# A change to a kernel

A Trainium2 kernel in raw Bass. Each change is traced through the code before it is run; then its result is given, and at the end why.

## The inputs

From the reference program:

~~~python
kernel_name = 'mk_xattn_ffn_d2_seqx_r8_58e187'
~~~

The reference program's inputs, by name, type and shape:

~~~text
x: float32 [32, 64, 256]
ctx_1024: float32 [32, 64, 128]
L0_xattn_Wq: float32 [256, 256]
L0_xattn_bq: float32 [256]
L0_xattn_Wk: float32 [128, 256]
L0_xattn_bk: float32 [256]
L0_xattn_Wv: float32 [128, 256]
L0_xattn_bv: float32 [256]
L0_xattn_Wkv_dca: float32 [128, 512]
L0_xattn_bkv_dca: float32 [512]
L0_xattn_qn_w: float32 [16]
L0_xattn_qn_b: float32 [16]
L0_xattn_kn_w: float32 [16]
L0_xattn_kn_b: float32 [16]
L0_xattn_kn_dca_w: float32 [16]
L0_xattn_kn_dca_b: float32 [16]
L0_xattn_Wo: float32 [256, 256]
L0_xattn_bo: float32 [256]
L0_ffn_gate_w: float32 [256, 768]
L0_ffn_up_w: float32 [256, 768]
L0_ffn_down_w: float32 [768, 256]
L0_ffn_gate_scale: float32 [768]
L0_ffn_up_scale: float32 [768]
L0_ffn_down_scale: float32 [256]
L1_xattn_Wq: float32 [256, 2048]
L1_xattn_Wk: float32 [128, 2048]
L1_xattn_Wv: float32 [128, 2048]
L1_xattn_Wo: float32 [2048, 256]
L1_xattn_gq: float32 [128]
L1_xattn_gk: float32 [128]
L1_ffn_w_gating: float32 [2, 256, 1024]
L1_ffn_w_linear: float32 [1024, 256]
~~~

## The kernel

This version passes the check below. Parts that the changes do not touch are left out, as marked.

~~~python
from contextlib import ExitStack
import numpy as np
import concourse.bass as bass
from concourse import mybir
F32 = mybir.dt.float32
F32R = mybir.dt.float32r
BF16 = mybir.dt.bfloat16
U32 = mybir.dt.uint32
U16 = mybir.dt.uint16
ALU = mybir.AluOpType
ACT = mybir.ActivationFunctionType
AX = mybir.AxisListType
P = 128
B, S, D, CD = 32, 64, 256, 128
ROWS = B * S
NT = ROWS // P
KD = D // P
PER = P // S
H = 16
LN_EPS = 1e-5
# ... lines 21 to 29 left out
J0 = I0 // P
GT = 4
GR = GT * P
NG = NT // GT
DH = 128
RMS_EPS = 1e-5
SCALE1 = DH ** -0.5
HC = 4
NC = H // HC
I1 = 1024
J1 = I1 // P
W0_COLS = KD * 2 * I0 + J0 * D
W1_COLS = KD * H * DH + H * DH
# ... lines 43 to 48 stand in the diff
RSQRT_MAGIC = float(0x5F3759DF)
def after(eng, sem, count):
    if isinstance(count, int) and count <= 0:
        return
    eng.wait_ge(sem, count)
def run_steps(eng, first, loop_first, loop_last, last, unroll, step):
    for i in range(first, loop_first):
        step(i, i % unroll)
    with eng.Fori(loop_first, loop_last - unroll + 1, unroll) as reg:
        for k in range(unroll):
            step(reg + k, (loop_first + k) % unroll)
    for i in range(loop_last, last):
        step(i, i % unroll)
def run_units(eng, step, tile):
# ... lines 63 to 85 left out
def live(i, n):
    return not isinstance(i, int) or 0 <= i < n
def build(nc, A, out):
    x_dram = A["x"].rearrange("b s d -> (b s) d").rearrange("(t p) d -> p t d", p=P)
    out_dram = out.rearrange("b s d -> (b s) d").rearrange("(t p) d -> p t d", p=P)
    ctx_rows = A["ctx_1024"].rearrange("b s d -> (b s) d")
    ctx_dram = ctx_rows.rearrange("(t p) d -> t p d", p=P)
    dup_dram = ctx_rows.rearrange("(t two s) d -> t s two d", two=PER, s=S)
    root = ExitStack()
    with root:
        def sb(stack, name, shape, dt=F32):
            return stack.enter_context(nc.sbuf_tensor(name, shape, dt))
        def sem(name):
            return root.enter_context(nc.semaphore(name))
        bank = [root.enter_context(nc.psum_tensor(f"bank{k}", [P, 512], F32)) for k in range(8)]
        x_sb = sb(root, "x_sb", [P, NT, D])
        ident = sb(root, "ident", [P, P])
        ones_col = sb(root, "ones_col", [P, 1])
        three_half = sb(root, "three_half", [P, 1])
# ... lines 105 to 112 stand in the diff
        down_sc = sb(root, "down_sc", [P, D])
        gq_gk = sb(root, "gq_gk", [P, 2])
        w2 = sb(root, "w2", [P, W2_COLS], BF16)
        w2_gu = w2[:, 0:KD * 2 * I1].rearrange("p (k s n) -> p k s n", k=KD, s=2)
        w2_down = w2[:, KD * 2 * I1:W2_COLS].rearrange("p (j n) -> p j n", j=J1)
# ... lines 118 to 121 left out
        w1_hi = sb(root, "w1_hi", [P, W1_COLS], F32R)
        w1_lo = sb(root, "w1_lo", [P, W1_COLS], F32R)
        w1_q = [w[:, 0:KD * H * DH].rearrange("p (k n) -> p k n", k=KD) for w in (w1_hi, w1_lo)]
        w1_k = [w[:, KD * H * DH:W1_COLS] for w in (w1_hi, w1_lo)]
# ... lines 126 to 131 left out
        c_xhat = sb(root, "c_xhat", [P, 2, D])
# ... lines 133 to 164 left out
        oT = sb(sa, "oT", [P, KD, P])
        sa.close()
        xT_hi = sb(root, "xT_hi", [P, KD, ROWS], F32R)
        xT_lo = sb(root, "xT_lo", [P, KD, ROWS], F32R)
        sf = ExitStack()
# ... lines 170 to 175 stand in the diff
        hid_lo = sb(sf, "hid_lo", [P, 2, GR], F32R)
        y_tmp = sb(sf, "y_tmp", [P, 2, D])
        sf.close()
# ... lines 179 to 186 stand in the diff
        c_ctx = sb(sc, "c_ctx", [P, 2, CD])
        c_dup = sb(sc, "c_dup", [P, 2, PER, CD])
        c_dup_hi = sb(sc, "c_dup_hi", [P, 2, PER, CD], F32R)
        c_dup_lo = sb(sc, "c_dup_lo", [P, 2, PER, CD], F32R)
        c_cT_hi = sb(sc, "c_cT_hi", [P, 2, P], F32R)
# ... lines 192 to 195 left out
        k_sq = sb(sc, "k_sq", [P, HC, DH])
        k_sc = sb(sc, "k_sc", [P, 2, HC, DH])
# ... lines 198 to 226 left out
        x_in, w_in, bias_in = sem("x_in"), sem("w_in"), sem("bias_in")
# ... lines 228 to 230 left out
        rs = sem("row_rstd_steps")
# ... lines 232 to 244 left out
        o_done, o_evac, y_done = sem("o_done"), sem("o_evac"), sem("y_done")
        x_biased, x_updated = sem("x_biased"), sem("x_updated")
        stored = sem("stored")
        cent_ready, sum_ready, max_ready, shifted = sem("cent_ready"), sem("sum_ready"), sem("max_ready"), sem("shifted")
        row_steps = sem("row_steps")
# ... lines 250 to 256 stand in the diff
        f_scaled, f_updated = sem("f_scaled"), sem("f_updated")
        w2_magic, w2_added, w2_ready = sem("w2_magic"), sem("w2_added"), sem("w2_ready")
        wvo_in, g_in = sem("wvo_in"), sem("g_in")
        wvT_done, wvT_ready, m_done, m_hi_ready, m_lo_ready = sem("wvT_done"), sem("wvT_ready"), sem("m_done"), sem("m_hi_ready"), sem("m_lo_ready")
        c_ctx_in = [sem("c_ctx_in0"), sem("c_ctx_in1")]
        c_dup_in = [sem("c_dup_in0"), sem("c_dup_in1")]
        g_ready, sums_set = sem("g_ready"), sem("sums_set")
        c_xhat_ready, cxT_done, cxT_hi, cxT_lo = sem("c_xhat_ready"), sem("cxT_done"), sem("cxT_hi"), sem("cxT_lo")
# ... lines 265 to 282 left out
        d_rounded_y, d_updated = sem("d_rounded_y"), sem("d_updated")
        k_bank = (bank[1], bank[7])
        block = root.enter_context(nc.Block())
        A_FIRST, A_LOOP0, A_LOOP1, A_LAST = -1, 5, NT - 1, NT + 3
# ... lines 287 to 299 stand in the diff
                eng.wait_ge(done, base + n + 1)
                eng.tensor_tensor(tmp, tmp, half, ALU.mult).then_inc(done, 1)
                eng.wait_ge(done, base + n + 2)
                eng.tensor_tensor(tmp, three_half[:, :].to_broadcast(tmp.shape), tmp, ALU.subtract).then_inc(done, 1)
                eng.wait_ge(done, base + n + 3)
                eng.tensor_tensor(y, y, tmp, ALU.mult).then_inc(done, 1)
        def first_guess(eng, done, base, half, var_sum, scale, eps, y):
            eng.tensor_scalar(half, var_sum, scale * 0.5, eps * 0.5, ALU.mult, ALU.add).then_inc(done, 1)
            eng.tensor_scalar(y, var_sum, scale, eps, ALU.mult, ALU.add).then_inc(done, 1)
            eng.wait_ge(done, base + 2)
# ... lines 310 to 315 stand in the diff
            else:
                bits, exponent = U16, 0x7F80
# ... lines 318 to 334 stand in the diff
            sp.dma_start(wraw[:, 0:D], A["L0_xattn_Wk"]).then_inc(w_in, 16)
            sp.dma_start(wraw[:, D:2 * D], A["L0_xattn_Wv"]).then_inc(w_in, 16)
            sp.dma_start(wraw[:, 2 * D:4 * D], A["L0_xattn_Wkv_dca"]).then_inc(w_in, 16)
            sp.dma_start(wraw[:, 4 * D:6 * D].rearrange("p (k n) -> p k n", k=KD),
                         A["L0_xattn_Wq"].rearrange("(k p) n -> p k n", p=P)).then_inc(w_in, 16)
            sp.dma_start(wo0[:, :, :], A["L0_xattn_Wo"].rearrange("(k p) n -> p k n", p=P)).then_inc(w_in, 16)
            n = 0
            def bias(dst, src):
                nonlocal n
                sp.dma_start(dst, src).then_inc(bias_in, 16)
                n += 1
            bias(bo_bc[:, :], A["L0_xattn_bo"].partition_broadcast(P))
            bias(bqk[:, 0, :], A["L0_xattn_bq"].partition_broadcast(P))
            bias(ln_w[:, 0, :], A["L0_xattn_qn_w"].partition_broadcast(P))
# ... lines 349 to 363 left out
            for s, name in enumerate(("L0_ffn_gate_w", "L0_ffn_up_w")):
                sp.dma_start(w0_raw[:, 0:KD * 2 * I0].rearrange("p (k s n) -> p k s n", k=KD, s=2)[:, :, s, :],
                             A[name].rearrange("(k p) n -> p k n", p=P)).then_inc(w0_in, 16)
            sp.dma_start(w0_raw[:, KD * 2 * I0:W0_COLS].rearrange("p (j n) -> p j n", j=J0),
                         A["L0_ffn_down_w"].rearrange("(j p) n -> p j n", p=P)).then_inc(w0_in, 16)
            sp.dma_start(gate_sc[:, :], A["L0_ffn_gate_scale"].rearrange("(j p) -> p j", p=P),
                         allow_slow_non_contiguous=True).then_inc(sc_in, 16)
            sp.dma_start(up_sc[:, :], A["L0_ffn_up_scale"].rearrange("(j p) -> p j", p=P),
                         allow_slow_non_contiguous=True).then_inc(sc_in, 16)
            sp.dma_start(down_sc[:, :], A["L0_ffn_down_scale"].partition_broadcast(P)).then_inc(sc_in, 16)
            def step(i, k):
                t = i + 1
                if live(t, NT):
                    after(sp, xT_done, t - 1)
# ... lines 378 to 394 stand in the diff
            def load(t, par):
                sp.dma_start(c_ctx[:, par, :], ctx_dram[t]).then_inc(c_ctx_in[par], 16)
                for copy in range(2):
                    sp.dma_start(c_dup[copy * S:(copy + 1) * S, par, :, :], dup_dram[t]).then_inc(c_dup_in[par], 16)
            load(0, 0)
            load(1, 1)
            for t in range(2, NT):
                sp.wait_ge(cT_done, t - 1)
                sp.wait_ge(dup_ready, t - 1)
                load(t, t % 2)
            for g in range(NG):
                rows = slice(GT * g, GT * (g + 1))
                sp.wait_ge(d_updated, GT * (g + 1))
                sp.dma_start(out_dram[:, rows, :], x_sb[:, rows, :]).then_inc(stored, 16)
            sp.wait_ge(stored, NG * 16)
        @block.gpsimd
        def _(pool):
            pool.memset(ident[:, :], 0.0).then_inc(consts, 1)
# ... lines 413 to 415 left out
            pool.affine_select(out=ident[:, :], in_=ident[:, :], compare_op=ALU.not_equal, fill=1.0,
                               base=0, pattern=[[-1, P]], channel_multiplier=1).then_inc(consts, 1)
# ... lines 418 to 423 left out
            pool.wait_ge(x_in, 16)
            def step(i, k):
# ... lines 426 to 433 left out
                if live(t, NT):
# ... lines 435 to 437 left out
                    base = NEWT_N * t
# ... lines 439 to 453 left out
                if live(c, W0_CHUNKS):
                    pool.wait_ge(magic_steps, 2 * c + 2)
                    cols = bass.ds(c * W_CHUNK, W_CHUNK)
# ... lines 457 to 461 left out
            def step(g, j, par):
                u = J0 * g + j
                cols = bass.ds(u * W_CHUNK, W_CHUNK)
# ... lines 465 to 485 left out
            def tile(t, tp):
                pool.wait_ge(dup_hi, t + 1)
                pool.tensor_tensor(c_dup_lo[:, tp, :, :], c_dup[:, tp, :, :], c_dup_hi[:, tp, :, :].bitcast(F32), ALU.subtract).then_inc(dup_ready, 1)
            run_units(pool, step, tile)
            def rounded(t, k):
                pool.wait_ge(d_magic, 2 * (t + 1))
                pool.tensor_tensor(d_xhat[:, k, :], d_xhat[:, k, :], d_rnd[:, k, :], ALU.add).then_inc(d_rounded, 1)
                pool.wait_ge(d_rounded, t + 1)
                pool.tensor_tensor(d_xhat[:, k, :], d_xhat[:, k, :], d_rnd[:, k, :], ALU.subtract).then_inc(d_xhat_ready, 1)
            for t in range(GT):
                rounded(t, t % 2)
            def hidden8(u, par):
                pool.wait_ge(hid_added, u + 1)
                after(pool, d_down_done, u - 1)
                pool.tensor_tensor(hid8[:, par, :], hid_r[:, par, :], h_rnd[:, par, :], ALU.subtract).then_inc(hid8_ready, 1)
# ... lines 501 to 506 left out
            run_groups(pool, J1, 0, step)
            hidden8(NG * J1 - 1, 1)
        @block.vector
        def _(dve):
            dve.wait_ge(w_hi_ready, 3)
            main = wraw[:, 0:2 * D].rearrange("p (h two d) -> p two h d", two=2, d=HD0)
            dve.tensor_tensor(wkv_lo[:, :, 0, :].rearrange("p s (h d) -> p s h d", d=HD0), main,
                              wkv_hi[:, :, 0, :].bitcast(F32).rearrange("p s (h d) -> p s h d", d=HD0), ALU.subtract).then_inc(w_lo_ready, 1)
            dve.tensor_tensor(wkv_lo[:, :, 1, :], wraw[:, 2 * D:4 * D].rearrange("p (s n) -> p s n", s=2),
                              wkv_hi[:, :, 1, :].bitcast(F32), ALU.subtract).then_inc(w_lo_ready, 1)
            dve.tensor_tensor(wq_lo[:, :, :], wraw[:, 4 * D:6 * D].rearrange("p (k n) -> p k n", k=KD),
                              wq_hi[:, :, :].bitcast(F32), ALU.subtract).then_inc(w_lo_ready, 1)
            dve.wait_ge(consts, 4)
# ... lines 520 to 526 stand in the diff
                par = k % 2
                nxt = (k + 1) % 2
                t = i + 1
                if live(t, NT):
                    after(dve, xT_done, t - 1)
                    dve.tensor_scalar(a_xhat[:, nxt, :], x_sb[:, t, :], row_stats[:, t, 0:1], row_rstd[:, t, :],
                                      ALU.subtract, ALU.mult).then_inc(xhat_ready, 1)
                t = i
                if live(t, NT):
                    base = LN_N * t
# ... lines 537 to 539 left out
                    dve.tensor_tensor(flat, bank[1][:, :], bqk[:, :, :].rearrange("p s n -> p (s n)"), ALU.add).then_inc(ln_steps, 1)
                    dve.wait_ge(ln_steps, base + 1)
                    dve.tensor_reduce(qk_mean[:, :], qk_cent[:, :, :], AX.X, ALU.add).then_inc(ln_steps, 1)
                    dve.wait_ge(ln_steps, base + 2)
                    dve.tensor_scalar(qk_mean[:, :], qk_mean[:, :], 1.0 / HD0, None, ALU.mult).then_inc(ln_steps, 1)
                    dve.wait_ge(ln_steps, base + 3)
                    dve.tensor_tensor(qk_cent[:, :, :], qk_cent[:, :, :],
                                      qk_mean[:, :].unsqueeze(2).to_broadcast([P, 2 * H, HD0]), ALU.subtract).then_inc(cent_ready, 1)
                t = i - 2
                if live(t, NT):
                    dve.wait_ge(exp_ready, 2 * t + 2)
                    dve.tensor_reduce(ssum[:, 0, :], prob[:, par, :, 0:MAIN], AX.X, ALU.add).then_inc(sum_ready, 1)
                    dve.tensor_reduce(ssum[:, 1, :], prob[:, par, :, MAIN:S], AX.X, ALU.add).then_inc(sum_ready, 1)
# ... lines 553 to 556 left out
                if live(t, NT):
                    base = LN_N * t + 3
# ... lines 559 to 563 left out
                if live(t, NT):
                    dve.wait_ge(s_group, GRP * (t + 1))
                    for c in range(2):
                        half = bank[5 + c][:, :].rearrange("p (h s) -> p h s", s=S)
# ... lines 568 to 577 left out
                if live(t, NT):
                    dve.wait_ge(max_ready, 4 * (t + 1))
                    after(dve, pt_done, t - 1)
                    for c in range(2):
                        half = bank[5 + c][:, :].rearrange("p (h s) -> p h s", s=S)
                        hh = slice(c * H // 2, (c + 1) * H // 2)
                        for seg, (lo, hi) in enumerate(((0, MAIN), (MAIN, S))):
                            dve.tensor_tensor(prob[:, nxt, hh, lo:hi], half[:, :, lo:hi],
                                              smax[:, seg, hh].unsqueeze(2).to_broadcast([P, H // 2, hi - lo]),
                                              ALU.subtract).then_inc(shifted, 1)
                t = i - 3
                if live(t, NT):
                    dve.wait_ge(y_done, t + 1)
                    dve.wait_ge(x_biased, t + 1)
                    dve.tensor_tensor(x_sb[:, t, :], bank[1][:, 0:D], x_sb[:, t, :], ALU.add).then_inc(x_updated, 1)
                    dve.wait_ge(x_updated, t + 1)
                    dve.bn_stats(row_bn[:, t, :], x_sb[:, t, :]).then_inc(row_steps, 1)
                t = i + 1
                if live(t, NT):
                    dve.wait_ge(xT_hi_ready, 3 * (t + 1))
                    after(dve, v_done, t - 1)
                    dve.tensor_tensor(a_xT_lo[:, nxt, :, :], bank[0][:, 0:D].rearrange("p (k n) -> p k n", k=KD),
                                      a_xT_hi[:, nxt, :, :].bitcast(F32), ALU.subtract).then_inc(xT_lo_ready, 1)
                    for seg, (lo, hi) in enumerate(((0, MAIN), (MAIN, S))):
                        for cp in range(2):
                            keys = bank[0][:, D:D + P].rearrange("p (b s) -> p b s", b=PER)[:, :, lo:hi]
                            dve.tensor_tensor(a_cT_lo[:, nxt, seg, :, cp, lo:hi], keys,
                                              a_cT_hi[:, nxt, seg, :, cp, lo:hi].bitcast(F32), ALU.subtract).then_inc(xT_lo_ready, 1)
                t = i
                if live(t, NT):
                    dve.wait_ge(v_done, t + 1)
                    after(dve, o_done, t - 1)
                    for b in range(PER):
                        for odd in range(2):
                            half = slice(odd * S, (odd + 1) * S)
                            place = v_blk[half, par, b, :, :].rearrange("p j (r w) -> p j r w", w=VSTEP)[:, :, :, odd * HD0:(odd + 1) * HD0]
                            src = bank[2][half, b * D:(b + 1) * D].rearrange("p (j r two d) -> p two j r d", j=2, two=2, d=HD0)[:, odd]
                            bsrc = bv[half, :].rearrange("p (j r two d) -> p two j r d", j=2, two=2, d=HD0)[:, odd]
                            dve.tensor_tensor(place, src, bsrc, ALU.add).then_inc(v_ready, 1)
                c = i + 1
# ... lines 618 to 628 stand in the diff
                                  ALU.subtract, ALU.mult).then_inc(f_xhat_ready, 1)
            def transposed_lo(t, k):
                dve.wait_ge(fT_hi, t + 1)
# ... lines 632 to 663 stand in the diff
                dve.tensor_tensor(w2[:, cols], w2_raw[:, cols], rnd[:, par, :], ALU.subtract).then_inc(w2_ready, 1)
            def group_output(g):
                for b in range(2):
                    if b == 0:
                        dve.wait_ge(down_done, J0 * (g + 1))
                    after(dve, f_updated, GT * g + 2 * b)
                    two = bank[4 + b][:, :].rearrange("p (r n) -> p r n", r=2)
                    rows = x_sb[:, bass.ds(GT * g + 2 * b, 2), :]
                    dve.tensor_tensor(y_tmp[:, :, :], two, down_sc[:, :].unsqueeze(1).to_broadcast([P, 2, D]), ALU.mult).then_inc(f_scaled, 1)
                    dve.wait_ge(f_scaled, 2 * g + b + 1)
                    dve.tensor_tensor(rows, y_tmp[:, :, :], rows, ALU.add).then_inc(f_updated, 2)
                    dve.wait_ge(f_updated, GT * g + 2 * b + 2)
                    for r in range(2):
                        dve.bn_stats(row_bn[:, GT * g + 2 * b + r, :], x_sb[:, GT * g + 2 * b + r, :]).then_inc(row_steps, 1)
# ... lines 678 to 683 stand in the diff
                                  m_hi[:, 2 * n:2 * n + 2, :].bitcast(F32).rearrange("p h n -> p (h n)"), ALU.subtract).then_inc(m_lo_ready, 1)
            dve.wait_ge(m_lo_ready, H // 2)
            dve.memset(sums[:, :, :], 1.0).then_inc(sums_set, 1)
# ... lines 687 to 708 stand in the diff
            ctx_lo(0, 0)
            def step(t, i, k, c):
                par = k % 2
                u = i - 1
                if live(u, NU):
                    dve.wait_ge(newton1, NEWT_N * (u + 1))
                    after(dve, kT_done, u - 1)
                    dve.tensor_tensor(k_sc[:, 1 - par, :, :], k_bank[1 - par][:, :].rearrange("p (h n) -> p h n", n=DH),
                                      rstd1[:, 1 - par, 0:HC].unsqueeze(2).to_broadcast([P, HC, DH]), ALU.mult).then_inc(k_scaled, 1)
                if live(i, NU):
                    dve.wait_ge(k_sq_ready, i + 1)
                    dve.tensor_reduce(sums[:, par, 0:HC], k_sq[:, :, :], AX.X, ALU.add).then_inc(k_sum_ready, 1)
# ... lines 721 to 730 left out
                if live(u, NU):
                    dve.wait_ge(p_exp, u + 1)
                    dve.tensor_reduce(psums[:, :], pr[:, par, :, :], AX.X, ALU.add).then_inc(psum_ready, 1)
                u = i - 4
                if live(u, NU):
                    dve.wait_ge(z_hi_ready, u + 1)
                    dve.tensor_tensor(z_lo[:, :, :].rearrange("p h n -> p (h n)"), bank[5][:, :],
                                      z_hi[:, :, :].bitcast(F32).rearrange("p h n -> p (h n)"), ALU.subtract).then_inc(z_lo_ready, 1)
# ... lines 739 to 743 left out
                if live(u, NU):
                    dve.wait_ge(pT_hi_ready, u + 1)
                    dve.tensor_tensor(pT_lo[:, :, :], bank[4][:, 0:HC // 2 * P].rearrange("p (c n) -> p c n", n=P),
                                      pT_hi[:, :, :].bitcast(F32), ALU.subtract).then_inc(pT_lo_ready, 1)
# ... lines 748 to 752 left out
                if live(u, NU):
# ... lines 754 to 756 left out
                    after(dve, pT_done, u - 1)
                    dve.tensor_tensor(pr[:, 1 - par, :, :], s4, pmax[:, :].unsqueeze(2).to_broadcast([P, HC, S]), ALU.subtract).then_inc(p_shifted, 1)
            def output(t):
                dve.wait_ge(out_done, NC * (t + 1))
                dve.tensor_tensor(x_sb[:, t, :], bank[6][:, 0:D], x_sb[:, t, :], ALU.add).then_inc(c_updated, 1)
# ... lines 762 to 769 stand in the diff
                                  ALU.subtract, ALU.mult).then_inc(d_normed, 1)
                dve.wait_ge(d_normed, t + 1)
# ... lines 772 to 777 stand in the diff
                    transposed8(GT * (g + 1) + j, j % 2)
                if live(u - 1, NG * J1):
                    hidden8(u - 1, 1 - par)
                if j == 2 and live(g - 1, NG):
                    group_output8(g - 1)
            def hidden8(u, par):
                dve.wait_ge(gelu_ready, u + 1)
                dve.tensor_tensor(hid_b[:, par, :], gelu_b[:, par, :], up_b[:, par, :], ALU.mult).then_inc(hid_b_ready, 1)
# ... lines 786 to 789 left out
                dve.tensor_tensor(hid_r[:, par, :], hid_b[:, par, :], h_rnd[:, par, :], ALU.add).then_inc(hid_added, 1)
            def group_output8(g):
                for b in range(2):
                    if b == 0:
                        dve.wait_ge(d_down_done, J1 * (g + 1))
# ... lines 795 to 799 left out
                    dve.tensor_tensor(rows, y_b[:, :, :], rows, ALU.add).then_inc(d_updated, 2)
# ... lines 801 to 804 left out
        def _(act):
            act.wait_ge(w_in, 5 * 16)
            main = wraw[:, 0:2 * D].rearrange("p (h two d) -> p two h d", two=2, d=HD0)
            act.activation(wkv_hi[:, :, 0, :].rearrange("p s (h d) -> p s h d", d=HD0), main, ACT.Copy).then_inc(w_hi_ready, 1)
# ... lines 809 to 811 left out
            def step(i, k):
# ... lines 813 to 819 left out
                if live(t, NT):
                    act.wait_ge(t_done, t + 1)
                    after(act, s_group, GRP * t)
                    for s in range(2):
                        act.activation(qkT[:, s, :, :].rearrange("p c n -> p (c n)"), bank[3 + s][:, :], ACT.Copy).then_inc(t_evac, 1)
                t = i - 2
                if live(t, NT):
                    act.wait_ge(pt_done, t + 1)
                    after(act, o_done, t)
                    for s in range(2):
                        act.activation(probT[:, 4 * s:4 * s + 4, :].rearrange("p c n -> p (c n)"), bank[3 + s][:, :], ACT.Copy).then_inc(pt_evac, 1)
# ... lines 831 to 836 left out
                if live(t, NT):
                    act.wait_ge(xT_done, t + 1)
                    after(act, v_done, t - 1)
                    act.activation(a_xT_hi[:, nxt, :, :], bank[0][:, 0:D].rearrange("p (k n) -> p k n", k=KD), ACT.Copy).then_inc(xT_hi_ready, 1)
                    keys = bank[0][:, D:D + P].rearrange("p (b s) -> p b s", b=PER)
                    for seg, (lo, hi) in enumerate(((0, MAIN), (MAIN, S))):
                        act.activation(a_cT_hi[:, nxt, seg, :, :, lo:hi],
                                       keys[:, :, lo:hi].unsqueeze(2).to_broadcast([P, PER, 2, hi - lo]), ACT.Copy).then_inc(xT_hi_ready, 1)
                t = i - 2
                if live(t, NT):
                    act.wait_ge(o_done, t + 1)
                    after(act, y_done, t)
                    act.activation(oT[:, :, :].rearrange("p k n -> p (k n)"), bank[7][:, 0:D], ACT.Copy).then_inc(o_evac, 1)
            run_steps(act, A_FIRST, A_LOOP0, A_LOOP1, A_LAST, 2, step)
# ... lines 851 to 859 stand in the diff
                act.activation(hid_hi[:, par, :], hid[:, par, :], ACT.Copy).then_inc(hid_hi_ready, 1)
            def step(g, j, par):
                u = J0 * g + j
                act.wait_ge(gate_done, u + 1)
                after(act, hid_ready, u - 1)
                act.activation(silu[:, par, :], bank[par][:, :], ACT.Silu, scale=gate_sc[:, j:j + 1]).then_inc(silu_ready, 1)
                if live(u - 1, NG * J0):
                    hidden_hi(u - 1, 1 - par)
# ... lines 868 to 873 stand in the diff
            hidden_hi(NG * J0 - 1, 1)
            for n in range(H // 2):
                if n % 2 == 0:
                    act.wait_ge(wvT_done, n // 2 + 1)
                    after(act, m_done, n)
# ... lines 879 to 888 stand in the diff
                act.activation(c_cT_hi[:, tp, :], bank[4][:, D:D + P], ACT.Copy).then_inc(cT_hi, 1)
            ctx_hi(0, 0)
            act.wait_ge(g_ready, 1)
            def step(t, i, k, c):
# ... lines 893 to 900 left out
                if live(u, NU):
                    act.wait_ge(kT_done, u + 1)
                    after(act, s_done, u - 1)
                    act.activation(kT[:, 1 - par, :, :].rearrange("p h n -> p (h n)"), bank[2][:, :], ACT.Copy, scale=gk_q[:, :]).then_inc(kT_ready, 1)
# ... lines 905 to 909 left out
                if live(u, NU):
                    act.wait_ge(z_done, u + 1)
                    after(act, out_done, u)
                    act.activation(z_hi[:, :, :].rearrange("p h n -> p (h n)"), bank[5][:, :], ACT.Copy).then_inc(z_hi_ready, 1)
                if live(i, NU):
# ... lines 915 to 918 left out
                    act.activation(qT[:, par, :, :].rearrange("p h n -> p (h n)"), bank[0][:, :], ACT.Copy).then_inc(qT_ready, 1)
# ... lines 920 to 960 left out
        def _(pe):
# ... lines 962 to 964 left out
            def step(i, k):
# ... lines 966 to 1031 left out
                if live(t, NT):
# ... lines 1033 to 1037 left out
                    nc.tensor.transpose(bank[0][:, D:D + P], a_ctx[:, nxt, :], ident[:, :]).then_inc(xT_done, 1)
# ... lines 1039 to 1050 left out
            run_steps(pe, A_FIRST, A_LOOP0, A_LOOP1, A_LAST, 2, step)
            pe.wait_ge(w0_steps, 2 * W0_CHUNKS)
            def transposed(t, k):
                pe.wait_ge(f_xhat_ready, t + 1)
                after(pe, fT_lo, t - 1)
# ... lines 1056 to 1061 stand in the diff
                u = J0 * g + j
                pe.wait_ge(hid_lo_ready, u + 1)
                if j == 0:
                    after(pe, f_updated, GT * g)
                for r in range(GT):
                    for n, part in enumerate((hid_hi, hid_lo)):
                        last = nc.tensor.matmul(bank[4 + r // 2][:, (r % 2) * D:(r % 2 + 1) * D],
                                                part[:, par, r * P:(r + 1) * P], w0_down[:, j, :],
                                                start=j == 0 and n == 0 and r % 2 == 0,
                                                stop=j == J0 - 1 and n == 1, skip_group_check=True)
                last.then_inc(down_done, 1)
            def step(g, j, par):
                u = J0 * g + j
                rows = bass.ds(g * GR, GR)
                if j == 0:
                    pe.wait_ge(fT_lo, GT * (g + 1))
                for s, (done, free) in enumerate(((gate_done, silu_ready), (up_done, hid_ready))):
                    after(pe, free, u - 1)
                    for kk in range(KD):
                        w = w0_gu[:, kk, s, j * P:(j + 1) * P]
                        nc.tensor.matmul(bank[2 * s + par][:, :], w, xT_hi[:, kk, rows], start=kk == 0, stop=False)
                        last = nc.tensor.matmul(bank[2 * s + par][:, :], w, xT_lo[:, kk, rows], start=False, stop=kk == KD - 1)
                    last.then_inc(done, 1)
# ... lines 1085 to 1090 stand in the diff
                    down(g - 1, J0 + j - 2, par)
# ... lines 1092 to 1099 stand in the diff
                    for hh in range(HC):
                        last = nc.tensor.transpose(bank[0][:, hh * P:(hh + 1) * P], wv_raw[:, 2 * n + hh, :], ident[:, :])
                    last.then_inc(wvT_done, 1)
                    pe.wait_ge(wvT_ready, n // 2 + 1)
                after(pe, m_lo_ready, n - 1)
                for e in range(2):
                    h = 2 * n + e
# ... lines 1107 to 1119 stand in the diff
                nc.tensor.transpose(bank[4][:, D:D + P], c_ctx[:, tp, :], ident[:, :]).then_inc(cT_done, 1)
            ctx_T(0, 0)
            def step(t, i, k, c):
                par, tp = k % 2, k // NC
                if live(i, NU):
# ... lines 1125 to 1127 left out
                    cols = slice(c * HC * DH, (c + 1) * HC * DH)
                    three(k_bank[par][:, :], (c_cT_hi[:, tp, :], c_cT_lo[:, tp, :]), (w1_k[0][:, cols], w1_k[1][:, cols]), True, True).then_inc(k_done, 1)
# ... lines 1130 to 1133 left out
                if live(u, NU):
# ... lines 1135 to 1138 left out
                    for odd in range(2):
# ... lines 1140 to 1147 left out
                        last.then_inc(z_done if odd else z_even, 1)
# ... lines 1149 to 1260 left out
~~~

## The check

Each version is built for the chip and then run in the instruction-level simulator with its race detector on. The run must end, and the outputs must be finite and agree with the reference within bounds. A version can fail by a data race, a semaphore race, a deadlock, NaN or inf, wrong values, a read of memory that it has not written, or a refusal by the build. The simulator fills memory that was never written with NaN and refuses most reads of bytes that still belong to an earlier tile. The race detector takes semaphore waits and drains, with what follows from them, as order. Queue order serves between TensorE's matmuls and transposes, except in the row-tile case below; on another engine it does not order a compute instruction's write after an earlier compute instruction's read, whatever the distance. It also counts as data races, when nothing orders them, two engines on one PSUM bank and 32-partition quadrant, reads included; two matmuls from different row tiles of one tiling mode into one bank and quadrant; and two Pool instructions in which different Q7 cores both read or both write the same 16 partitions, the cores being counted from each operand's start partition. A wait on an engine's compute instruction covers its earlier compute instructions. Most reads of SBUF or PSUM bytes last written under another tensor's name are refused, padding included.

## Change 1, to the kernel above

~~~diff
--- before.py
+++ after.py
@@ -43,6 +43,8 @@
 W2_COLS = KD * 2 * I1 + J1 * D
 W_CHUNK = 256
 W0_CHUNKS = W0_COLS // W_CHUNK
+W_PIECE = 1024
+W_PIECES = W1_COLS // W_PIECE
 NU = NT * NC
 E4M3_LEAST = 2.0 ** -6
 VSTEP = P + PAD
@@ -105,8 +107,8 @@
         row_stats = sb(root, "row_stats", [P, NT, 2])
         row_bn = sb(root, "row_bn", [P, NT, 6])
         row_rstd = sb(root, "row_rstd", [P, NT, 1])
-        row_u = sb(root, "row_u", [P, NT])
-        row_v = sb(root, "row_v", [P, NT])
+        row_u = sb(root, "row_u", [P, GT])
+        row_v = sb(root, "row_v", [P, GT])
         rnd = sb(root, "rnd", [P, 2, W_CHUNK])
         gate_sc = sb(root, "gate_sc", [P, J0])
         up_sc = sb(root, "up_sc", [P, J0])
@@ -170,6 +172,7 @@
         w2_raw = sb(sf, "w2_raw", [P, W2_COLS])
         w1_raw = sb(sf, "w1_raw", [P, W1_COLS])
         f_xhat = sb(sf, "f_xhat", [P, 2, D])
+        f_next = sb(sf, "f_next", [P, 2, D])
         silu = sb(sf, "silu", [P, 2, GR])
         hid = sb(sf, "hid", [P, 2, GR])
         hid_hi = sb(sf, "hid_hi", [P, 2, GR], F32R)
@@ -179,8 +182,8 @@
         sm = ExitStack()
         m_hi = sb(sm, "m_hi", [P, H, D], F32R)
         sv = ExitStack()
-        wv_raw = sb(sv, "wv_raw", [P, H, DH])
-        wo_raw = sb(sv, "wo_raw", [P, H, D])
+        wv_raw = w1_raw[:, 0:H * DH].rearrange("p (h n) -> p h n", h=H)
+        wo_raw = w1_raw[:, H * DH:H * (DH + D)].rearrange("p (h n) -> p h n", h=H)
         wvT = sb(sv, "wvT", [P, HC, CD])
         sv.close()
         sc = ExitStack()
@@ -250,7 +253,7 @@
         s_group = sem("s_group")
         w0_in, sc_in = sem("w0_in"), sem("sc_in")
         magic_steps, w0_steps = sem("magic_steps"), sem("w0_steps")
-        w1_in, w1_hi_ready, w1_lo_ready = sem("w1_in"), sem("w1_hi_ready"), sem("w1_lo_ready")
+        w1_in, w2_in, w1_hi_ready, w1_lo_ready = sem("w1_in"), sem("w2_in"), sem("w1_hi_ready"), sem("w1_lo_ready")
         f_xhat_ready, fT_done, fT_hi, fT_lo = sem("f_xhat_ready"), sem("fT_done"), sem("fT_hi"), sem("fT_lo")
         gate_done, up_done, down_done = sem("gate_done"), sem("up_done"), sem("down_done")
         silu_ready, hid_ready, hid_hi_ready, hid_lo_ready = sem("silu_ready"), sem("hid_ready"), sem("hid_hi_ready"), sem("hid_lo_ready")
@@ -287,13 +290,13 @@
         GUESS_N, NEWT_N, AFF_N = 4, 12, 4
         LN_N = 4 + GUESS_N
         BIAS_DMAS = 4 + PER * (4 + 2 + 4)
-        RS_N = NT + GUESS_N + NEWT_N
+        RS_N = 6 + GUESS_N + NEWT_N
         def clip_u(n):
             return min(n, NU) if isinstance(n, int) else n
         def clip(n):
             return min(n, NT) if isinstance(n, int) else n
-        def newton_steps(eng, done, base, y, half, tmp):
-            for n in range(0, NEWT_N, 4):
+        def newton_steps(eng, done, base, y, half, tmp, first=0, last=NEWT_N):
+            for n in range(first, last, 4):
                 if n:
                     eng.wait_ge(done, base + n)
                 eng.tensor_tensor(tmp, y, y, ALU.mult).then_inc(done, 1)
@@ -310,6 +313,11 @@
             eng.tensor_scalar(y.bitcast(U32), y.bitcast(U32), 1, None, ALU.logical_shift_right).then_inc(done, 1)
             eng.wait_ge(done, base + 3)
             eng.tensor_scalar(y.bitcast(U32), y.bitcast(U32), -1.0, RSQRT_MAGIC, ALU.mult, ALU.add).then_inc(done, 1)
+        def weights_in(eng, g, j):
+            chunks = W_PIECE // W_CHUNK
+            if isinstance(g, int) and g == 0 and (J0 * g + j) % chunks == 0 or isinstance(g, int) is False and j == 0:
+                for s in (w1_in, w2_in):
+                    eng.wait_ge(s, 16 * (j // chunks + 1) if isinstance(g, int) else 16 * W_PIECES)
         def e4m3_magic(eng, done, base, w, magic, power=None):
             if power is None:
                 power, bits, exponent = magic, U32, 0x7F800000
@@ -318,17 +326,32 @@
             eng.tensor_scalar(power.bitcast(bits), w.bitcast(bits), exponent, None, ALU.bitwise_and).then_inc(done, 1)
             eng.wait_ge(done, base + 1)
             eng.tensor_scalar(magic, power, E4M3_LEAST, 1.5 * 2.0 ** 20, ALU.max, ALU.mult).then_inc(done, 1)
-        def row_rstd_all(dve, phase):
-            base = phase * RS_N
-            dve.wait_ge(row_steps, NT * (phase + 1))
-            for t in range(NT):
-                dve.bn_aggr(row_stats[:, t, :], row_bn[:, t, :]).then_inc(rs, 1)
-            base += NT
-            dve.wait_ge(rs, base)
-            first_guess(dve, rs, base, row_u[:, :], row_stats[:, :, 1], 1.0, LN_EPS, row_rstd[:, :, 0])
-            dve.wait_ge(rs, base + GUESS_N)
-            newton_steps(dve, rs, base + GUESS_N, row_rstd[:, :, 0], row_u[:, :], row_v[:, :])
-            dve.wait_ge(rs, base + GUESS_N + NEWT_N)
+        def row_guess(dve, phase, g):
+            tiles = bass.ds(GT * g, GT)
+            even, odd = row_bn[:, tiles, 1:3], row_bn[:, tiles, 4:6]
+            base = RS_N * (NG * phase + g)
+            dve.wait_ge(row_steps, NT * phase + GT * (g + 1))
+            after(dve, rs, base)
+            u, v, mean, var = row_u[:, :], row_v[:, :], row_stats[:, tiles, 0], row_stats[:, tiles, 1]
+            dve.tensor_tensor(u, even[:, :, 0], odd[:, :, 0], ALU.add).then_inc(rs, 1)
+            dve.tensor_tensor(v, even[:, :, 0], odd[:, :, 0], ALU.subtract).then_inc(rs, 1)
+            dve.tensor_tensor(var, even[:, :, 1], odd[:, :, 1], ALU.add).then_inc(rs, 1)
+            dve.wait_ge(rs, base + 3)
+            dve.tensor_scalar(mean, u, 0.5, None, ALU.mult).then_inc(rs, 1)
+            dve.tensor_tensor(v, v, v, ALU.mult).then_inc(rs, 1)
+            dve.wait_ge(rs, base + 5)
+            dve.scalar_tensor_tensor(var, v, D / 4, var, ALU.mult, ALU.add).then_inc(rs, 1)
+            dve.wait_ge(rs, base + 6)
+            first_guess(dve, rs, base + 6, u, var, 1.0 / D, LN_EPS, row_rstd[:, tiles, 0])
+        def row_newton(dve, phase, g, first=0, last=NEWT_N):
+            base = RS_N * (NG * phase + g) + 6 + GUESS_N
+            dve.wait_ge(rs, base + first)
+            newton_steps(dve, rs, base, row_rstd[:, bass.ds(GT * g, GT), 0], row_u[:, :], row_v[:, :], first, last)
+            dve.wait_ge(rs, base + last)
+        def row_rstd_of(dve, phase, groups):
+            for g in groups:
+                row_guess(dve, phase, g)
+                row_newton(dve, phase, g)
         @block.sync
         def _(sp):
             sp.dma_start(x_sb[:, :, :], x_dram).then_inc(x_in, 16)
@@ -378,17 +401,24 @@
                     sp.dma_start(a_ctx[:, (k + 1) % 2, :], ctx_dram[t]).then_inc(ctx_in[(k + 1) % 2], 16)
             run_steps(sp, A_FIRST, A_LOOP0, A_LOOP1, A_LAST, 2, step)
             sp.wait_ge(x_updated, NT)
-            sp.dma_start(w1_raw[:, 0:KD * H * DH].rearrange("p (k n) -> p k n", k=KD),
-                         A["L1_xattn_Wq"].rearrange("(k p) n -> p k n", p=P)).then_inc(w1_in, 16)
-            sp.dma_start(w1_raw[:, KD * H * DH:W1_COLS], A["L1_xattn_Wk"]).then_inc(w1_in, 16)
-            for s in range(2):
-                sp.dma_start(w2_raw[:, 0:KD * 2 * I1].rearrange("p (k s n) -> p k s n", k=KD, s=2)[:, :, s, :],
-                             A["L1_ffn_w_gating"][s].rearrange("(k p) n -> p k n", p=P)).then_inc(w1_in, 16)
-            sp.dma_start(w2_raw[:, KD * 2 * I1:W2_COLS].rearrange("p (j n) -> p j n", j=J1),
-                         A["L1_ffn_w_linear"].rearrange("(j p) n -> p j n", p=P)).then_inc(w1_in, 16)
-            sp.wait_ge(f_updated, NT)
-            sp.dma_start(wv_raw[:, :, :], A["L1_xattn_Wv"].rearrange("p (h n) -> p h n", h=H)).then_inc(wvo_in, 16)
-            sp.dma_start(wo_raw[:, :, :], A["L1_xattn_Wo"].rearrange("(h p) n -> p h n", p=P)).then_inc(wvo_in, 16)
+            wide = [A["L1_xattn_Wq"][k * P:(k + 1) * P, :] for k in range(KD)] + [A["L1_xattn_Wk"]]
+            gu = [A["L1_ffn_w_gating"][s][k * P:(k + 1) * P, :] for k in range(KD) for s in range(2)]
+            down = A["L1_ffn_w_linear"].rearrange("(j p) n -> p j n", p=P)
+            for piece in range(W_PIECES):
+                cols = slice(piece * W_PIECE, (piece + 1) * W_PIECE)
+                half = slice(piece % 2 * W_PIECE, (piece % 2 + 1) * W_PIECE)
+                sp.dma_start(w1_raw[:, cols], wide[piece // 2][:, half]).then_inc(w1_in, 16)
+                if piece < 2 * KD:
+                    sp.dma_start(w2_raw[:, cols], gu[piece]).then_inc(w2_in, 16)
+                else:
+                    js = slice((piece - 2 * KD) * J1 // 2, (piece - 2 * KD + 1) * J1 // 2)
+                    sp.dma_start(w2_raw[:, cols].rearrange("p (j n) -> p j n", n=D), down[:, js, :]).then_inc(w2_in, 16)
+            sp.wait_ge(w1_lo_ready, H * DH // W_CHUNK)
+            sp.dma_start(wv_raw, A["L1_xattn_Wv"].rearrange("p (h n) -> p h n", h=H)).then_inc(wvo_in, 16)
+            for half in range(2):
+                hs = slice(half * H // 2, (half + 1) * H // 2)
+                sp.wait_ge(w1_lo_ready, (H * DH + (half + 1) * H // 2 * D) // W_CHUNK)
+                sp.dma_start(wo_raw[:, hs, :], A["L1_xattn_Wo"].rearrange("(h p) n -> p h n", p=P)[:, hs, :]).then_inc(wvo_in, 16)
             for n, name in enumerate(("gq", "gk")):
                 sp.dma_start(gq_gk[:, n:n + 1], A["L1_xattn_" + name].rearrange("(p n) -> p n", n=1)).then_inc(g_in, 16)
             sp.wait_ge(m_lo_ready, H // 2)
@@ -520,7 +550,7 @@
             dve.wait_ge(x_in, 16)
             for t in range(NT):
                 dve.bn_stats(row_bn[:, t, :], x_sb[:, t, :]).then_inc(row_steps, 1)
-            row_rstd_all(dve, 0)
+            row_rstd_of(dve, 0, range(NG))
             dve.wait_ge(zeros, 4)
             dve.wait_ge(bias_in, BIAS_DMAS * 16)
             def step(i, k):
@@ -618,11 +648,11 @@
                 if live(c, W0_CHUNKS):
                     after(dve, w0_steps, 2 * (c - 1))
                     e4m3_magic(dve, magic_steps, 2 * c, w0_raw[:, bass.ds(c * W_CHUNK, W_CHUNK)], rnd[:, nxt, :])
+                if isinstance(i, int) and i == NT + 1:
+                    row_rstd_of(dve, 1, range(NG - 1))
             dve.wait_ge(w0_in, 3 * 16)
             run_steps(dve, A_FIRST, A_LOOP0, A_LOOP1, A_LAST, 2, step)
-            row_rstd_all(dve, 1)
             dve.wait_ge(sc_in, 3 * 16)
-            dve.wait_ge(w1_in, 5 * 16)
             def transposed(t, k):
                 after(dve, fT_done, t - 1)
                 dve.tensor_scalar(f_xhat[:, k, :], x_sb[:, t, :], row_stats[:, t, 0:1], row_rstd[:, t, :],
@@ -632,32 +662,51 @@
                 cols = bass.ds(t * P, P)
                 dve.tensor_tensor(xT_lo[:, :, cols], bank[6 + k][:, 0:D].rearrange("p (k n) -> p k n", k=KD),
                                   xT_hi[:, :, cols].bitcast(F32), ALU.subtract).then_inc(fT_lo, 1)
+            def xhat(t, k, to):
+                after(dve, cxT_done, t - 1)
+                dve.tensor_scalar(to[:, k, :], x_sb[:, t, :], row_stats[:, t, 0:1], row_rstd[:, t, :],
+                                  ALU.subtract, ALU.mult).then_inc(c_xhat_ready, 1)
+            def xhat_lo(t, k):
+                dve.wait_ge(cxT_hi, t + 1)
+                cols = bass.ds(t * P, P)
+                dve.tensor_tensor(xT_lo[:, :, cols], bank[6 + k][:, 0:D].rearrange("p (k n) -> p k n", k=KD),
+                                  xT_hi[:, :, cols].bitcast(F32), ALU.subtract).then_inc(cxT_lo, 1)
             for t in range(GT):
                 transposed(t, t % 2)
                 transposed_lo(t, t % 2)
+            row_rstd_of(dve, 1, range(NG - 1, NG))
             def step(g, j, par):
                 u = J0 * g + j
                 t = GT * (g + 1) + j
                 more = j < GT and live(t, NT)
                 if more:
                     transposed(t, j % 2)
-                if j < J0:
-                    dve.wait_ge(up_done, u + 1)
-                    dve.wait_ge(silu_ready, u + 1)
-                    after(dve, hid_lo_ready, u - 1)
-                    dve.scalar_tensor_tensor(hid[:, par, :], bank[2 + par][:, :], up_sc[:, j:j + 1], silu[:, par, :],
-                                             ALU.mult, ALU.mult).then_inc(hid_ready, 1)
+                dve.wait_ge(up_done, u + 1)
+                dve.wait_ge(silu_ready, u + 1)
+                after(dve, hid_lo_ready, u - 1)
+                dve.scalar_tensor_tensor(hid[:, par, :], bank[2 + par][:, :], up_sc[:, j:j + 1], silu[:, par, :],
+                                         ALU.mult, ALU.mult).then_inc(hid_ready, 1)
                 if more:
                     transposed_lo(t, j % 2)
+                early = j >= 2 and live(g - 1, NG)
+                if j == 2 and early:
+                    row_newton(dve, 2, g - 1, 4)
+                if early:
+                    xhat(GT * (g - 1) + j - 2, j % 2, f_next)
                 cols = bass.ds(u * W_CHUNK, W_CHUNK)
+                weights_in(dve, g, j)
                 dve.wait_ge(w1_hi_ready, u + 1)
                 dve.tensor_tensor(w1_lo[:, cols], w1_raw[:, cols], w1_hi[:, cols].bitcast(F32), ALU.subtract).then_inc(w1_lo_ready, 1)
                 after(dve, w2_ready, u - 1)
                 e4m3_magic(dve, w2_magic, 2 * u, w2_raw[:, cols], rnd[:, par, :])
                 if live(u - 1, NG * J0):
                     round_w2(u - 1, 1 - par)
+                if early:
+                    xhat_lo(GT * (g - 1) + j - 2, 1 - j % 2)
                 if j == 1 and live(g - 1, NG):
                     group_output(g - 1)
+                    row_guess(dve, 2, g - 1)
+                    row_newton(dve, 2, g - 1, 0, 4)
             def round_w2(u, par):
                 cols = bass.ds(u * W_CHUNK, W_CHUNK)
                 dve.wait_ge(w2_added, u + 1)
@@ -678,6 +727,7 @@
             run_groups(dve, J0, 0, step)
             round_w2(NG * J0 - 1, 1)
             group_output(NG - 1)
+            row_rstd_of(dve, 2, range(NG - 1, NG))
             for n in range(H // 2):
                 dve.wait_ge(m_hi_ready, n + 1)
                 dve.tensor_tensor(m_lo[:, 2 * n:2 * n + 2, :].rearrange("p h n -> p (h n)"), bank[1 + n % 2][:, :],
@@ -687,22 +737,11 @@
             dve.wait_ge(sums_set, 1)
             dve.wait_ge(g_in, 2 * 16)
             dve.tensor_tensor(gk_q[:, :], gq_gk[:, 0:1], gq_gk[:, 1:2], ALU.mult).then_inc(g_ready, 1)
-            row_rstd_all(dve, 2)
-            def xhat(t, k):
-                after(dve, cxT_done, t - 1)
-                dve.tensor_scalar(c_xhat[:, k, :], x_sb[:, t, :], row_stats[:, t, 0:1], row_rstd[:, t, :],
-                                  ALU.subtract, ALU.mult).then_inc(c_xhat_ready, 1)
-            def xhat_lo(t, k):
-                dve.wait_ge(cxT_hi, t + 1)
-                cols = bass.ds(t * P, P)
-                dve.tensor_tensor(xT_lo[:, :, cols], bank[6 + k][:, 0:D].rearrange("p (k n) -> p k n", k=KD),
-                                  xT_hi[:, :, cols].bitcast(F32), ALU.subtract).then_inc(cxT_lo, 1)
-            def all_xhat(t, k):
-                if live(t, NT):
-                    xhat(t, k)
-                if live(t - 1, NT):
-                    xhat_lo(t - 1, 1 - k)
-            run_steps(dve, 0, 2, NT, NT + 1, 2, all_xhat)
+            for t in range(NT - GT, NT + 1):
+                if t < NT:
+                    xhat(t, t % 2, c_xhat)
+                if t > NT - GT:
+                    xhat_lo(t - 1, (t - 1) % 2)
             def ctx_lo(t, tp):
                 dve.wait_ge(cT_hi, t + 1)
                 dve.tensor_tensor(c_cT_lo[:, tp, :], bank[4][:, D:D + P], c_cT_hi[:, tp, :].bitcast(F32), ALU.subtract).then_inc(cT_lo, 1)
@@ -762,8 +801,8 @@
                 dve.wait_ge(c_updated, t + 1)
                 dve.bn_stats(row_bn[:, t, :], x_sb[:, t, :]).then_inc(row_steps, 1)
             run_units(dve, step, lambda t, tp: None)
+            row_rstd_of(dve, 3, range(NG - 1))
             output(NT - 1)
-            row_rstd_all(dve, 3)
             def transposed8(t, k):
                 after(dve, dT_done, t - 1)
                 dve.tensor_scalar(d_xhat[:, k, :], x_sb[:, t, :], row_stats[:, t, 0:1], row_rstd[:, t, :],
@@ -772,6 +811,7 @@
                 e4m3_magic(dve, d_magic, 2 * t, d_xhat[:, k, :], d_rnd[:, k, :])
             for t in range(GT):
                 transposed8(t, t % 2)
+            row_rstd_of(dve, 3, range(NG - 1, NG))
             def step(g, j, par):
                 u = J1 * g + j
                 if j < GT and live(g + 1, NG):
@@ -851,9 +891,11 @@
             def transposed_hi(t, k):
                 act.wait_ge(fT_done, t + 1)
                 act.activation(xT_hi[:, :, bass.ds(t * P, P)], bank[6 + k][:, 0:D].rearrange("p (k n) -> p k n", k=KD), ACT.Copy).then_inc(fT_hi, 1)
+            def xhat_hi(t, k):
+                act.wait_ge(cxT_done, t + 1)
+                act.activation(xT_hi[:, :, bass.ds(t * P, P)], bank[6 + k][:, 0:D].rearrange("p (k n) -> p k n", k=KD), ACT.Copy).then_inc(cxT_hi, 1)
             for t in range(GT):
                 transposed_hi(t, t % 2)
-            act.wait_ge(w1_in, 5 * 16)
             def hidden_hi(u, par):
                 act.wait_ge(hid_ready, u + 1)
                 after(act, down_done, u - 1)
@@ -868,6 +910,9 @@
                 t = GT * (g + 1) + j
                 if j < GT and live(t, NT):
                     transposed_hi(t, j % 2)
+                if j >= 2 and live(g - 1, NG):
+                    xhat_hi(GT * (g - 1) + j - 2, 1 - j % 2)
+                weights_in(act, g, j)
                 cols = bass.ds(u * W_CHUNK, W_CHUNK)
                 act.activation(w1_hi[:, cols], w1_raw[:, cols], ACT.Copy).then_inc(w1_hi_ready, 1)
             run_groups(act, J0, 0, step)
@@ -879,10 +924,8 @@
                     act.activation(wvT[:, :, :].rearrange("p h n -> p (h n)"), bank[0][:, :], ACT.Copy).then_inc(wvT_ready, 1)
                 act.wait_ge(m_done, n + 1)
                 act.activation(m_hi[:, 2 * n:2 * n + 2, :].rearrange("p h n -> p (h n)"), bank[1 + n % 2][:, :], ACT.Copy).then_inc(m_hi_ready, 1)
-            def all_xhat(t, k):
-                act.wait_ge(cxT_done, t + 1)
-                act.activation(xT_hi[:, :, bass.ds(t * P, P)], bank[6 + k][:, 0:D].rearrange("p (k n) -> p k n", k=KD), ACT.Copy).then_inc(cxT_hi, 1)
-            run_steps(act, 0, 2, NT, NT, 2, all_xhat)
+            for t in range(NT - GT, NT):
+                xhat_hi(t, t % 2)
             def ctx_hi(t, tp):
                 act.wait_ge(cT_done, t + 1)
                 after(act, k_done, NC * (t - 1))
@@ -1056,6 +1099,11 @@
                 for kk in range(KD):
                     last = nc.tensor.transpose(bank[6 + k][:, kk * P:(kk + 1) * P], f_xhat[:, k, kk * P:(kk + 1) * P], ident[:, :])
                 last.then_inc(fT_done, 1)
+            def xhat_T(t, k, par, source):
+                pe.wait_ge(c_xhat_ready, t + 1)
+                for kk in range(KD):
+                    last = nc.tensor.transpose(bank[6 + k][:, kk * P:(kk + 1) * P], source[:, par, kk * P:(kk + 1) * P], ident[:, :])
+                last.then_inc(cxT_done, 1)
             for t in range(GT):
                 transposed(t, t % 2)
             def down(g, j, par):
@@ -1085,6 +1133,8 @@
                 t = GT * (g + 1) + j
                 if j < GT and live(t, NT):
                     transposed(t, j % 2)
+                if j >= 2 and live(g - 1, NG):
+                    xhat_T(GT * (g - 1) + j - 2, 1 - j % 2, j % 2, f_next)
                 if j >= 2:
                     down(g, j - 2, par)
                 elif live(g - 1, NG):
@@ -1092,8 +1142,8 @@
             run_groups(pe, J0, 0, step)
             down(NG - 1, J0 - 2, 0)
             down(NG - 1, J0 - 1, 1)
-            pe.wait_ge(x_in, 16)
-            pe.wait_ge(wvo_in, 2 * 16)
+            pe.wait_ge(w2_ready, NG * J0)
+            pe.wait_ge(wvo_in, 3 * 16)
             for n in range(H // 2):
                 if n % 2 == 0:
                     after(pe, wvT_ready, n // 2)
@@ -1107,13 +1157,9 @@
                     last = nc.tensor.matmul(bank[1 + n % 2][:, e * D:(e + 1) * D], wvT[:, h % HC, :], wo_raw[:, h, :], start=True, stop=True)
                 last.then_inc(m_done, 1)
             pe.wait_ge(m_lo_ready, H // 2)
-            def all_xhat(t, k):
-                pe.wait_ge(c_xhat_ready, t + 1)
+            for t in range(NT - GT, NT):
                 after(pe, cxT_lo, t - 1)
-                for kk in range(KD):
-                    last = nc.tensor.transpose(bank[6 + k][:, kk * P:(kk + 1) * P], c_xhat[:, k, kk * P:(kk + 1) * P], ident[:, :])
-                last.then_inc(cxT_done, 1)
-            run_steps(pe, 0, 2, NT, NT, 2, all_xhat)
+                xhat_T(t, t % 2, t % 2, c_xhat)
             pe.wait_ge(cxT_lo, NT)
             def ctx_T(t, tp):
                 pe.wait_ge(c_ctx_in[tp], 8 * (t - tp) + 16)
~~~

### Trace

1. The hunks in order.
 - Constants: `W_PIECE = 1024`, `W_PIECES = W1_COLS // W_PIECE`.
 - `row_u`, `row_v` shrink to [P, GT].
 - `f_next` is added in `sf`; `wv_raw`, `wo_raw` become views of `w1_raw`.
 - Semaphore `w2_in` is added; `w1_in` changes meaning.
 - `RS_N` and `newton_steps` change; `weights_in` is added; `row_guess`, `row_newton`, `row_rstd_of` replace `row_rstd_all`.
 - SP: L1 weights load in pieces, then `wv_raw`/`wo_raw` after `w1_lo_ready` counts.
 - DVE: row statistics by group; `xhat`/`xhat_lo` move into the L0 FFN step; the old full waits on `w1_in` go.
 - ACT: `xhat_hi` moves, the `w1_in` wait goes, `weights_in` is added.
 - PE: `xhat_T` into banks 6 and 7 inside the step; `wvo_in` becomes 3*16; a `w2_ready` wait is added.

2. Sizes. `W1_COLS` = 2*16*128 + 16*128 = 6144; `W2_COLS` = 4096 + 2048 = 6144. Thus `W_PIECES` = 6 and a piece holds 4 chunks of 256. One chunk per step u gives NG*J0 = 24, so J0 = 6. Wq rows are 2048 wide, so pieces 0 to 3 are two halves of two k blocks and 4, 5 are Wk. For w2, pieces 0 to 3 are the four (k, s) blocks of 1024, and 4, 5 are four j rows of 256 each. Shapes and layout agree.

3. Row statistics. Do `row_bn[..., 1:3]` and `4:6` give the right variance? With mean and sum of squares for even and odd, `var` = M2e + M2o + (D/4)(me-mo)^2, scaled by 1/D in `first_guess`. The arithmetic is right if those are the fields; the Trainium skill does not say. Increments: 3 + 2 + 1 = 6, then 4, then 12; `RS_N` = 22. Bases: phase 0 g 0 gives 0; phase 1 g 3 gives 22*7 = 154; phase 2 g 0 gives 176. Calls occur in that order, phase 1 groups 0 to 2 at i = 17 and group 3 after four `transposed`.

4. Is `row_guess` ahead of its data? At i = 17 the DVE has issued updates through t = 14, so the wait for 16 + 12 = 28 `row_steps` is met by tiles 0 to 11. Group 3 needs 32, and all updates precede it. Phase 2 g needs 32 + 4(g+1), issued by `group_output(g)` just before. Phase 3 groups 0 to 2 need 60 before `output(15)`; this closes provided the unprinted caller issues `output` through t = 14.

5. `row_u`/`row_v` are now shared between groups. Phase 2 splits Newton: steps 0 to 3 at j = 1, the rest at j = 2. No other `row_guess` falls between, and `row_newton` resumes with `wait_ge(rs, base + 4)`. A following guess does `after(dve, rs, base)`, which covers all earlier uses.

6. Banks 6 and 7 in the FFN step. At j = 2, `transposed` uses bank 6, `xhat_T` uses bank 6 + 1 = 7. Bank 7 held the j = 1 transpose. Is its read over? PE waits `c_xhat_ready`, whose DVE instruction follows `transposed_lo` of j = 1 and j = 2, and that followed `fT_hi`. At j = 3 `transposed` takes bank 7: it waits `f_xhat_ready`, issued by DVE after `xhat_lo` at j = 2. At j = 4 and 5 the same chain holds with banks 7 and 6. The next group's j = 0 takes bank 6 after j = 5's `xhat_lo`. Order is carried by semaphores throughout.

7. `xT_hi`/`xT_lo` of group g-1 are overwritten at g. Their matmuls for gate and up were queued on PE before `xhat_T`, so `cxT_done` covers them for ACT, and `cxT_hi` passes that to DVE. `f_next` is written in slot j%2 with `after(cxT_done, t - 1)`, which covers the transpose of t - 2; the slot is free.

8. `wv_raw` over `w1_raw` columns 0 to 2047: SP waits `w1_lo_ready` >= 8, so chunks 0 to 7 are converted by DVE, and ACT read each first. `wo_raw` halves wait 16 and 24, columns 2048 to 4095 and 4096 to 6143. As views they keep the name `w1_raw`. PE waits `wvo_in` 48 for three DMAs, the full total.

9. Memory of `sm`: `m_hi` (16 KiB) and `wvT` (2 KiB) lie over the closed `sf`, near `w2_raw` (24 KiB). PE's `wait_ge(w2_ready, NG * J0)` orders the first `wvT` and `m_hi` writes after all `w2_raw` reads. The exact layout depends on lines partly left out; nothing printed conflicts.

10. Now the piece loads. SP issues, with no wait between pieces, six `.then_inc(w1_in, 16)` and six `.then_inc(w2_in, 16)`. The old code waited `w1_in` at 5*16, the whole total. The new `weights_in` at g = 0, j = 0 waits `16 * (0 // 4 + 1)` = 16, and at j = 4 waits 32; for a register g at j = 0 it waits 96. Does 16 mean that piece 0 has landed?

11. All six DMAs of `w1_in` may be in flight. The Trainium skill's DMA page says that each participating engine posts its own +1 when its data lands, that completion is not FIFO per issuing engine, and that a wait on a running count can pass before the earlier DMA has fully landed, since a later DMA's completions fill the count. So 16 on `w1_in` can be reached with, for example, 15 increments of piece 0 and one of piece 1. Then ACT reads `w1_raw[:, 0:256]` while a share of piece 0 is missing.

12. Does something else order the pieces? SP's earlier `wait_ge(x_updated, NT)` stands before all of them; the next SP wait is `w1_lo_ready` >= 8, after all twelve issues. ACT and DVE reach the first `weights_in` with no other wait on SP or on these loads. Neither semaphore is split by piece, unlike `c_ctx_in` and `c_dup_in`, which have one per parity. The suspicion stands: two engines (ACT and DVE) wait at 16 and 32 on counts which different DMAs can meet.

13. Whether `run_groups` peels further integer g beyond 0, where `weights_in` emits nothing, lies in left-out lines; it is not needed for the finding.

14. Weighing. The statistics, banks, overlays and counts close. The partial waits on `w1_in` and `w2_in` do not: they are in the first group, on every schedule, and are of the form where increments of several DMAs can satisfy one wait. A data race on `w1_raw` is the consequence of the same thing, ranked second. The forecast is a semaphore race at the `wait_ge` in `weights_in`.

Verdict before the run: it fails with a semaphore race (chance of passing: 12 in 100).

### Result

The version failed with a semaphore race.

~~~text
SemaphoreRace: Activation (I-5704) waits for semaphore $146 w1_in >= 16, which can be met by SP (I-122) (incremented it to 16) and also by SP (I-132) (incremented it to 96): on hardware the wait may pass after either.
~~~

## Trying a fix

Steps 10 to 12 found this. Activation's `w1_in >= 16` is its `weights_in` wait at `j == 0`; SP's I-122 and I-132, reaching 16 and 96, are increments on that one semaphore. The repair tried here orders each piece's increments after the preceding pieces', on `w2_in` too.

~~~diff
--- before.py
+++ after.py
@@ -408,4 +408,6 @@
                 cols = slice(piece * W_PIECE, (piece + 1) * W_PIECE)
                 half = slice(piece % 2 * W_PIECE, (piece % 2 + 1) * W_PIECE)
+                for s in (w1_in, w2_in):
+                    after(sp, s, 16 * piece)
                 sp.dma_start(w1_raw[:, cols], wide[piece // 2][:, half]).then_inc(w1_in, 16)
                 if piece < 2 * KD:
~~~

SP issues a piece only after both earlier totals are complete, so 16 means piece 0 alone, 32 means pieces 0 and 1, and 96 stays the total. Later increments follow the counted ones. No semaphore or space is added, and SP waits only on its own loads, so no cycle arises. The remaining risks are a fault hidden until now, or an integer group beyond 0 in the left-out `run_groups`, which would lack its load wait. Those weigh moderately. Chance of passing: 73 in 100.

The patched version stopped with an error in the simulator.

~~~text
ValueError: sem-ge-reg wait on semaphore #180 (cxT_done) compares with register DVE_tmp_3472 = -1, which the hardware reads as unsigned 4294967295. A wait value must be between 0 and 2147483647.
~~~

### A second try, on top of the first

The semaphore race is gone, and a second fault that it hid now shows. The new message names a register wait on `cxT_done` with value -1. In the vector step, `xhat(GT * (g - 1) + j - 2, j % 2, f_next)` at `g` 1, `j` 2 passes tile 4*0 + 2 - 2 = 0, and `after(dve, cxT_done, t - 1)` makes -1. `after` drops only Python integers at or below 0. The change brought tile 0 into this register form. A repair has to keep the slot free without that value. Slot `t % 2` was last read by transpose `t - 2`. DVE has already run `xhat_lo(t - 2)`, which waited `cxT_hi >= t - 1`, and ACT had waited `cxT_done >= t - 1` before that. The tail, tiles 12 to 15, has the same order, so the wait is redundant. The other moved waits use `t + 1` or bases of 0 or more.

~~~diff
--- before.py
+++ after.py
@@ -666,5 +666,4 @@
                                   xT_hi[:, :, cols].bitcast(F32), ALU.subtract).then_inc(fT_lo, 1)
             def xhat(t, k, to):
-                after(dve, cxT_done, t - 1)
                 dve.tensor_scalar(to[:, k, :], x_sb[:, t, :], row_stats[:, t, 0:1], row_rstd[:, t, :],
                                   ALU.subtract, ALU.mult).then_inc(c_xhat_ready, 1)
~~~

The negative value disappears with the wait. The order it gave remains through PE's `cxT_done`, ACT's `cxT_hi` and DVE's `xhat_lo`, which precedes every reuse of a slot in `f_next` and `c_xhat`. Tiles 12 and 13 are the first that this phase puts in `c_xhat`. No count changes and no wait is added, so no deadlock can come from this. What remains is a further hidden fault in the overlays or left-out lines. Chance of passing: 74 in 100.

The patched version passed the check.

The run confirms both patches together, in the simulator; nothing was run on a chip. Dropping the wait cures the second fault, since `cxT_hi` already carries its order. The SP chain cures the race but orders more than needed: it gives up the overlap of one piece's loads with the next piece's. "The other moved waits use `t + 1` or bases of 0 or more" is false: the tail has `after(pe, cxT_lo, t - 1)`, with integer values 11 to 14.

## Why change 1 failed

The rule is that of the Trainium skill's DMA page: a DMA's 16 increments come from engines that finish independently, so a partial count shared by DMAs in flight identifies none of them. The kernel before the change waited for the full total, `5 * 16`. The DVE waits and those on `w2_in` shared the fault. A chip can be harmed: ACT could convert stale bytes of `w1_raw`, as the same page reports stale reads for this pattern.

The second fault has its own rule, given by the simulator's message: a wait value lies between 0 and 2147483647, and a negative register is read as a huge unsigned count. A helper that skips counts at or below 0 while building cannot do so for a register. Before the change `run_steps(dve, 0, 2, NT, NT + 1, 2, all_xhat)` peeled tiles 0 and 1 as Python integers, so the wait was skipped for them.

The trace in hindsight. Steps 10 to 12 decided the first fault, and their counts hold: 6144 / 1024 = 6 pieces, 6 * 16 = 96, twelve issues before SP's wait for 8. Step 12's "no other wait on SP" is too wide: the DVE also waits for `sc_in`, loaded by SP, but those loads are issued before the pieces and do not order them.

Step 14's "The statistics, banks, overlays and counts close" is false for the counts. Step 7 took `after(cxT_done, t - 1)` as good for every tile and did not work out its value at tile 0, where `g` is a register. Its conclusion that the slot is free holds, even without that wait.

Step 3's field order, step 4's unprinted caller and step 9's layout rested on unseen facts; the patched version leaves those lines alone and passes, which bears them out as far as the check goes. Step 14's data race on `w1_raw` is the same missing order and was never reported separately.

To carry over. When one full-total wait on several DMAs is split into partial waits, check that the count cannot be met by increments of a DMA that it does not mean. When a step moves into a loop over a register, work out each wait value at the first iteration: a build-time skip of counts at or below 0 no longer applies.
